# Eight-layer network of cross-attention, expert, local, multi-head and gated-expert layers

A Trainium2 kernel in raw Bass, and a series of changes to it. Each change is traced through the code, then its result is given.

The kernel runs eight layers over four blocks of 512 rows and keeps the residual in `X`. The tensor engine writes every product into one of six PSUM slots: two `WIDE`, two `SMALL` and two `ACC`. The class `Slots` gives each slot a made and a read semaphore; `start` waits until the slot's previous job has been read, and the reading engine raises that count. In an attention unit of eight steps the scalar engine turns scores into `Eexp`, the tensor engine sums values into `PV`, and the vector and scalar engines join, divide and add the result. Each engine runs its own stream, and the `hook` calls of the tensor, vector and scalar engines slip stages of the coming units and the tail of the previous attention unit between the steps.

## The inputs

The reference program's inputs, by name, type and shape:

~~~text
x: float32 [4, 512, 128]
ctx_1024: float32 [4, 77, 128]
condB_tau: float32 [4]
fside_BxS2_0: float32 [4, 77]
condB_pt: float32 [4]
_lenS2: int32 [4]
L0_xcond_Wq: float32 [128, 128]
L0_xcond_bq: float32 [128]
L0_xcond_Wk: float32 [128, 128]
L0_xcond_bk: float32 [128]
L0_xcond_Wv: float32 [128, 128]
L0_xcond_bv: float32 [128]
L0_xcond_Wo: float32 [128, 128]
L0_xcond_bo: float32 [128]
L0_ffn_router_w: float32 [128, 16]
L0_ffn_router_b: float32 [16]
L0_ffn_w1: float32 [16, 128, 256]
L0_ffn_b1: float32 [16, 256]
L0_ffn_w2: float32 [16, 256, 128]
L0_ffn_b2: float32 [16, 128]
L1_xcond_Wq: float32 [128, 128]
L1_xcond_bq: float32 [128]
L1_xcond_Wk: float32 [128, 128]
L1_xcond_bk: float32 [128]
L1_xcond_Wv: float32 [128, 128]
L1_xcond_bv: float32 [128]
L1_xcond_Wo: float32 [128, 128]
L1_xcond_bo: float32 [128]
L1_ffn_Wr: float32 [128, 8]
L1_ffn_br: float32 [8]
L1_ffn_W1: float32 [8, 128, 256]
L1_ffn_b1: float32 [8, 256]
L1_ffn_W2: float32 [8, 256, 128]
L1_ffn_b2: float32 [8, 128]
L2_xcond_W_a: float32 [128, 128]
L2_xcond_W_c: float32 [128, 256]
L2_ffn_in_proj_w: float32 [384, 128]
L2_ffn_in_proj_b: float32 [384]
L2_ffn_out_w: float32 [128, 128]
L2_ffn_out_b: float32 [128]
L2_ffn_ln1_g: float32 [128]
L2_ffn_ln1_b: float32 [128]
L2_ffn_router_w: float32 [8, 128]
L2_ffn_router_b: float32 [8]
L2_ffn_w1: float32 [8, 128, 128]
L2_ffn_b1: float32 [8, 128]
L2_ffn_w2: float32 [8, 128, 128]
L2_ffn_b2: float32 [8, 128]
L2_ffn_ln2_g: float32 [128]
L2_ffn_ln2_b: float32 [128]
L3_xcond_Wq: float32 [128, 128]
L3_xcond_bq: float32 [128]
L3_xcond_Wk: float32 [128, 128]
L3_xcond_bk: float32 [128]
L3_xcond_Wv: float32 [128, 128]
L3_xcond_bv: float32 [128]
L3_xcond_Wo: float32 [128, 128]
L3_xcond_bo: float32 [128]
L3_ffn_gate_w: float32 [16, 128]
L3_ffn_gate_bias: float32 [16]
L3_ffn_w1: float32 [16, 64, 128]
L3_ffn_w2: float32 [16, 128, 64]
L3_ffn_w3: float32 [16, 64, 128]
L3_ffn_ws1: float32 [64, 128]
L3_ffn_ws2: float32 [128, 64]
L3_ffn_ws3: float32 [64, 128]
~~~

## The kernel

This version passes the check below. Parts that the changes do not touch are left out, as marked.

~~~python
from contextlib import ExitStack
import numpy as np
import concourse.bass as bass
from concourse import mybir
from concourse.alu_op_type import AluOpType as ALU
F32 = mybir.dt.float32
BF16 = mybir.dt.bfloat16
U32 = mybir.dt.uint32
I32 = mybir.dt.int32
ACT = mybir.ActivationFunctionType
AX = mybir.AxisListType
P = 128
NB = 4
SQ = 512
TPB = SQ // P
NT = NB * TPB
SK = 77
CK = NB * SK
NH = 16
DK = P // NH
NG = 4
HPG = NH // NG
PAIRS = NH // 2
EPS = 1e-5
ATT_SCALE = float(np.float32(1.0) / np.sqrt(np.float32(DK)))
BIG = 1e30
WINDOW, DEV_POW, MASKED = 16.0, 128.0, 1e9
ATTN, MOE, LOCAL, MHA, GLU = "attn", "moe", "local", "mha", "glu"
LAYERS = [ATTN, MOE, ATTN, MOE, LOCAL, MHA, ATTN, GLU]
NL = len(LAYERS)
ATTN_NO = {0: 0, 2: 1, 6: 2}
EXPERTS = {1: 16, 3: 8, 5: 8, 7: 16}
HIDDEN_CHUNKS = {1: 2, 3: 2, 5: 1}
GLU_PAIRS = 9
ROWS = {}
ROWS_N = 0
# ... lines 37 to 41 left out
CONSTS = {}
CONSTS_N = 0
# ... lines 44 to 47 left out
COLS = {}
COLS_N = 0
# ... lines 50 to 53 left out
WIDE = ("wide0", "wide1")
SMALL = ("small0", "small1")
ACC = ("acc0", "acc1")
BANK = {"wide0": 0, "wide1": 2, "small0": 4, "small1": 5, "acc0": 6, "acc1": 7}
def num_row(h):
    return 32 * (h % 4) + 8 * ((h // 4) % 2) + 16 * (h // 8)
class Slots:
    def __init__(self, made, read):
        self.made, self.read = made, read
        self.uses = dict.fromkeys(BANK, 0)
        self.turn = {}
        self.where = {}
# ... lines 66 to 72 left out
    def before(self, job):
        slot, n = self.where[job]
        return (self.read[slot], n - 1) if n > 1 else None
    def is_made(self, job):
        slot, n = self.where[job]
        return self.made[slot], n
    def is_read(self, job):
        slot, n = self.where[job]
        return self.read[slot], n
    def bank(self, job):
        return BANK[self.where[job][0]]
def build(nc, A, out):
    with ExitStack() as ctx:
        def sb(name, shape, dt=F32):
            return ctx.enter_context(nc.sbuf_tensor("s_" + name, shape, dt))
        def sem(name):
            return ctx.enter_context(nc.semaphore(name))
        PS = ctx.enter_context(nc.psum_tensor("psum_all", [P, 8, 512], F32))
        X = sb("x_resid", [P, NT, P])
        XN = sb("x_normed", [P, NT, P])
        XT = sb("x_turned", [P, NB, SQ])
# ... lines 94 to 113 left out
        QKV = arena[:, 0:6144].rearrange("p (t s c) -> p t s c", t=NB, s=TPB)
        PROD = arena[:, 6144:8192]
        H5 = sb("h5", [P, NT, P])
        PV5 = w1[3][:, :, :].rearrange("p e c -> p (e c)")
        LCTX = w2[3][:, :, :, :].rearrange("p e c d -> p (e c d)").rearrange("p (t j d) -> p t j d", t=NB, j=TPB)
# ... lines 119 to 129 left out
        KB = spare[:, 1078:1078 + 3 * HPG * CK // 2].bitcast(BF16).rearrange("p (j h s) -> p j h s", j=3, h=HPG)
# ... lines 131 to 137 left out
        QS = 3
# ... lines 139 to 146 left out
        ES = 3
        HS = 3
# ... lines 149 to 153 left out
        LPT = T1[:, 0:2, :, :].rearrange("p a b c -> p (a b c)").bitcast(F32).rearrange("p (b c) -> p b c", b=NB)
        LS = (T2[:, 0:2, :, :].rearrange("p a b c -> p (a b c)").bitcast(F32)[:, 0:NB * TPB * SK]
              .rearrange("p (b i s) -> p b i s", b=NB, i=TPB))
        C = sb("combine", [P, NT, 16])
# ... lines 158 to 173 left out
        ident = consts[:, 0:128]
        def const(name, n=P):
            a, b = CONSTS[name]
            return consts[0:n, a:b]
        def row(name, n=P):
            a, b = ROWS[name]
            return rows[0:n, a:b]
        def col(name, j=0):
            a = COLS[name][0] + j
            return cols[:, a:a + 1]
# ... lines 184 to 228 left out
        units = [(L, b) for L in range(NL) for b in range(NB)]
        attn_units = [(L, b) for L, b in units if LAYERS[L] == ATTN]
        n_attn = {u: i for i, u in enumerate(attn_units)}
        moe_units = [(L, b) for L, b in units if LAYERS[L] in (MOE, MHA, GLU)]
        n_moe = {u: i for i, u in enumerate(moe_units)}
        exp_units = [u for u in moe_units if LAYERS[u[0]] == MOE]
        n_exp = {u: i for i, u in enumerate(exp_units)}
        def steps_of(L):
            return PAIRS if LAYERS[L] == ATTN else GLU_PAIRS if LAYERS[L] == GLU else EXPERTS[L]
        def following(u):
            L, b = u
            if b < NB - 1:
                return (L, b + 1)
            return (L + 1, 0) if L + 1 < NL and LAYERS[L + 1] not in (LOCAL, MHA) else None
        def after_next(u):
            L, b = u
            v = (L, b + 2) if b + 2 < NB else (L + 1, b + 2 - NB)
            return v if v[0] < NL and LAYERS[v[0]] == ATTN else None
        PLACES = {
            "pe": {"front": 1, "Q": 3, "M0": 0, "M1": 1, "M2": 2, "M3": 3, "MT": 5, "R": 3, "CT": 6},
            "dve": {"front": 0, "Q": 3, "M0": 0, "M1": 1, "M2": 2, "M3": 3, "MT": 3, "R": 3, "CT": 6},
            "act": {"front": 2, "Q": 3, "M0": 0, "M1": 0, "M2": 0, "M3": 0, "MT": 6, "R": 3, "CT": 7},
        }
        def plan(u, engine):
            todo = []
            v = following(u)
            if v:
                todo += [(stage, *v) for stage in (("M0", "M1", "M2", "M3", "MT") if LAYERS[v[0]] == ATTN
                                                   else ("front", "R", "CT"))]
            v = after_next(u)
            if v:
                todo += [(stage, *v) for stage in ("front", "Q")]
            todo = [(PLACES[engine][x[0]], *x) for x in todo]
            todo.sort(key=lambda x: x[0])
            return [(x[0] * steps_of(u[0]) // 8, *x[1:]) for x in todo]
        BEFORE = [("front", 0, 0), ("Q", 0, 0), ("front", 0, 1), ("Q", 0, 1)] + [
            (stage, 0, 0) for stage in ("M0", "M1", "M2", "M3", "MT")]
        norms = [("in", L, b) for stage, L, b in BEFORE if stage == "front"]
        for L, b in units:
            if LAYERS[L] == LOCAL:
                if b == 0:
                    norms += [("in", L, c) for c in range(NB)]
                continue
            if LAYERS[L] == MHA and b == 0:
                norms += [("in", L, c) for c in range(NB)] + [("ln1", L, c) for c in range(NB)]
            norms += [("in", *v) for _, stage, *v in plan((L, b), "dve") if stage == "front" and LAYERS[v[0]] != MHA]
            if LAYERS[L] == MHA:
                norms.append(("ln2", L, b))
        n_in = {x[1:]: i + 1 for i, x in enumerate(x for x in norms if x[0] == "in")}
        def values_summed(eng, n):
            u, p = divmod(n, PAIRS)
            g = p // 2
            if g % 2:
                eng.wait_ge(*slots.is_made(("PV", *attn_units[u], g // 2)))
            else:
                eng.wait_ge(s_pv, 2 * u + g // 2 + 1)
        def glu_summed(eng, n):
            b, p = divmod(n, GLU_PAIRS)
            if p < GLU_PAIRS - 1:
                eng.wait_ge(s_yglu, (GLU_PAIRS - 1) * b + p + 1)
            else:
                eng.wait_ge(*slots.is_made(("Y", 7, b)))
        block = ctx.enter_context(nc.Block())
        @block.tensor
        def _(pe):
            def start(job, kind):
                slots.take(job, kind)
                w = slots.before(job)
                if w:
                    pe.wait_ge(*w)
                return slots.bank(job)
            def finish(job, ins):
                ins.then_inc(slots.is_made(job)[0], 1)
            def have(job):
                pe.wait_ge(*slots.is_read(job))
            def turn(job, src, ready, value):
                pe.wait_ge(ready, value)
# ... lines 306 to 308 left out
                finish(job, mm)
            def front(L, b):
                turn(("T", L, b), XN[:, TPB * b:TPB * b + TPB, :], s_xn, n_in[L, b])
            def k_prep(a):
                pe.wait_ge(s_w["a"], 16 * 2)
                pe.wait_ge(s_c, 16 * 8)
                k = start(("K", a), SMALL)
                finish(("K", a), pe.matmul(PS[:, k, 0:CK], wattn[:, a, 1, :], ctxT[:, :], start=True, stop=True))
                k = start(("V", a), SMALL)
                for b in range(NB):
                    mm = pe.matmul(PS[0:SK, k, 128 * b:128 * b + 128], ctxT[:, SK * b:SK * b + SK],
                                   wattn[:, a, 2, :], start=True, stop=True)
                finish(("V", a), mm)
# ... lines 322 to 347 left out
            def attn_unit(L, b, hook):
                u = n_attn[L, b]
                def scores(p):
                    k = start(("S", L, b, p), WIDE)
                    for y in range(2):
                        h = 2 * p + y
                        keys = slice(SK * b, SK * b + SK)
                        pe.matmul(PS[0:SK, k + y, :], KS1[:, h, keys], T1[:, u % QS, h // HPG, :],
                                  start=True, stop=False)
                        mm = pe.matmul(PS[0:SK, k + y, :], KS2[:, h, keys], T2[:, u % QS, h // HPG, :],
                                       start=False, stop=True)
                    finish(("S", L, b, p), mm)
                have(("MT", L, b))
                pe.wait_ge(s_t2[u], 16 * 12)
                pe.wait_ge(s_v2, ATTN_NO[L] + 1)
                scores(0)
                scores(1)
                for p in range(PAIRS):
                    if p % 2:
                        g = p // 2
                        if g % 2 == 0:
                            k = start(("PV", L, b, g // 2), ACC)
                        have(("S", L, b, p - 1))
                        have(("S", L, b, p))
                        for j in range(HPG):
                            mm = pe.matmul(PS[32 * j:32 * j + 32, k, :], V2[:, b, HPG * g + j, :],
                                           Eexp[:, (PAIRS * u + p - 1 + j // 2) % ES, j % 2, :],
                                           start=(g % 2 == 0), stop=(g % 2 == 1))
                        if g % 2:
                            finish(("PV", L, b, g // 2), mm)
                        else:
                            mm.then_inc(s_pv, 1)
                    if p + 2 < PAIRS:
                        scores(p + 2)
                    hook(p)
            def attn_out(L, b):
                pe.wait_ge(s_prod, n_attn[L, b] + 1)
                k = start(("O", L, b), SMALL)
                for i in range(TPB):
                    mm = pe.matmul(PS[:, k, 128 * i:128 * i + 128], att[:, 5, 128 * i:128 * i + 128],
                                   wattn[:, ATTN_NO[L], 3, :], start=True, stop=True)
                finish(("O", L, b), mm)
            def route(L, b):
                have(("T2" if LAYERS[L] == MHA else "T", L, b))
                k = start(("R", L, b), SMALL)
                for i in range(TPB):
                    mm = pe.matmul(PS[:, k, 16 * i:16 * i + EXPERTS[L]], XT[:, b, 128 * i:128 * i + 128], rw[L],
                                   start=True, stop=True)
                finish(("R", L, b), mm)
            def turn_combine(L, b):
                n = n_moe[L, b]
# ... lines 399 to 407 left out
            def moe_unit(L, b, hook):
                E, NC = EXPERTS[L], HIDDEN_CHUNKS[L]
# ... lines 410 to 436 left out
            def glu_unit(L, b, hook):
# ... lines 438 to 449 left out
                for p in range(GLU_PAIRS):
# ... lines 451 to 463 left out
                    hook(p)
            def local_layer(L):
                for b in range(NB):
                    front(L, b)
# ... lines 468 to 499 left out
            def mha_layer(L):
                for b in range(NB):
                    front(L, b)
                pe.wait_ge(s_w["m5"], 16 * 3)
                for b in range(NB):
                    have(("T", L, b))
                    for i in range(TPB):
                        k = start(("QKV", b, i), SMALL)
                        finish(("QKV", b, i), pe.matmul(PS[:, k, 0:3 * P], XT[:, b, 128 * i:128 * i + 128],
                                                        win5[:, 0:3 * P], start=True, stop=True))
                pe.wait_ge(s_c5, TPB)
                for b in range(NB):
                    k = start(("AT", b), SMALL)
                    for i in range(TPB):
                        mm = pe.transpose(PS[:, k, 128 * i:128 * i + 128], LCTX[:, b, i, :], ident)
                    finish(("AT", b), mm)
                    have(("AT", b))
                    k = start(("AO", b), SMALL)
                    for i in range(TPB):
                        mm = pe.matmul(PS[:, k, 128 * i:128 * i + 128],
                                       hT[:, b % HS, b // HS, 128 * i:128 * i + 128],
                                       win5[:, 3 * P:4 * P], start=True, stop=True)
                    finish(("AO", b), mm)
                mha_front(L, 0)
                route(L, 0)
                turn_combine(L, 0)
            def mha_front(L, b):
                turn(("T2", L, b), H5[:, TPB * b:TPB * b + TPB, :], s_h5, b + 1)
            def stage_of(stage, L, b):
                if stage == "front":
                    (mha_front if LAYERS[L] == MHA else front)(L, b)
                elif stage == "Q":
                    project_q(L, b)
                elif stage == "MT":
                    turn_max(L, b)
                elif stage == "R":
                    route(L, b)
                elif stage == "CT":
                    turn_combine(L, b)
                else:
                    max_scores(L, b, int(stage[1]))
            k_prep(0)
            for x in BEFORE:
                stage_of(*x)
            for n, (L, b) in enumerate(units):
                if LAYERS[L] == LOCAL:
                    if b == 0:
                        local_layer(L)
                    continue
                if LAYERS[L] == MHA and b == 0:
                    mha_layer(L)
                todo = plan((L, b), "pe")
                prev = units[n - 1] if n and LAYERS[units[n - 1][0]] == ATTN else None
                def hook(step):
                    for at, *x in todo:
                        if at == step:
                            stage_of(*x)
                    if step == 3 and prev:
                        attn_out(*prev)
                    if step == 3 and (L, b) == (1, 2):
                        k_prep(1)
                    if step == 3 and (L, b) == (3, 1):
                        k_prep(2)
                {ATTN: attn_unit, MOE: moe_unit, MHA: moe_unit, GLU: glu_unit}[LAYERS[L]](L, b, hook)
        @block.vector
        def _(dve):
            count = [0] * (NL + 1)
            stage = [0]
            def link(ins):
                j = stage[0]
                count[j] += 1
                ins.then_inc(s_dve[j], 1)
                dve.wait_ge(s_dve[j], count[j])
            def made(job):
                dve.wait_ge(*slots.is_made(job))
                return slots.bank(job)
            def read(job, ins):
                ins.then_inc(slots.is_read(job)[0], 1)
            def settled(job):
                dve.wait_ge(*slots.is_read(job))
            def norm(which, L, b, src, dst, post=None):
                n = norms.index((which, L, b))
                if n >= 1:
# ... lines 583 to 598 left out
            def tiles(t, b):
                return t[:, TPB * b:TPB * b + TPB, :]
            def front(L, b):
                if L == 0:
                    dve.wait_ge(s_x[b], 16)
                norm("in", L, b, tiles(X, b), tiles(XN, b))
# ... lines 605 to 610 left out
            def k_prep(a):
                k = made(("K", a))
                read(("K", a), dve.tensor_scalar(kf[:, :], PS[:, k, 0:CK], col(f"bk{a}"), None, ALU.add))
                settled(("K", a))
                link(dve.tensor_copy(kparts[:, 0, :], kf[:, :]))
                link(dve.tensor_tensor(kr[:, :], kf[:, :], kparts[:, 0, :], ALU.subtract))
                link(dve.tensor_copy(kparts[:, 1, :], kr[:, :]))
                link(dve.tensor_tensor(kparts[:, 2, :], kr[:, :], kparts[:, 1, :], ALU.subtract))
                if a:
                    dve.wait_ge(s_ks[a - 1], 16 * 24)
                mask = const("head_mask")
                for j in range(3):
                    for h in range(HPG):
                        ins = dve.tensor_scalar(KB[:, j, h, :], kparts[:, j, :], mask[:, h:h + 1], None, ALU.mult)
                ins.then_inc(s_kb, 1)
                k = made(("V", a))
                dve.wait_ge(s_pool0, 3)
                v = PS[0:SK, k, :].rearrange("s (b h d) -> s b h d", b=NB, h=NH)
                bias = row(f"bv{a}", SK).rearrange("s (h d) -> s h d", h=NH)
                for half in range(2):
                    for sub in range(2):
                        hs = slice(8 * half + 4 * sub, 8 * half + 4 * sub + 4)
                        c0 = 16 * half + 8 * sub
                        for b in range(NB):
                            ins = dve.tensor_tensor(V2[:, b, hs, c0:c0 + DK], v[:, b, hs, :], bias[:, hs, :], ALU.add)
                read(("V", a), ins)
                settled(("V", a))
                dve.engine_nop().then_inc(s_v2, 1)
# ... lines 639 to 654 left out
            def max_scores(L, b, i):
# ... lines 656 to 658 left out
                for g in range(NG):
                    job = ("M", L, b, i, g)
                    k = made(job)
                    read(job, dve.tensor_reduce(nmx[:, u % 2, i, HPG * g:HPG * g + HPG],
                                                PS[:, k, 0:HPG * SK].rearrange("p (h s) -> p h s", h=HPG),
                                                AX.X, ALU.max, negate=True))
            def max_parts(L, b):
                u = n_attn[L, b]
                settled(("M", L, b, TPB - 1, NG - 2))
                settled(("M", L, b, TPB - 1, NG - 1))
                m = nmx[:, u % 2, :, :]
                link(dve.tensor_copy(nmxh[:, :, :], m))
                dve.tensor_copy(nmx2[:, u % 2, :, 0:NH], nmxh[:, :, :])
                dve.tensor_tensor(nmx2[:, u % 2, :, NH:2 * NH], m, nmxh[:, :, :], ALU.subtract).then_inc(s_nmx, 1)
            def join_heads(L, b):
                u = n_attn[L, b]
                low, high = const("low_rows"), const("high_rows")
                jb = ("PV", L, b, 1)
                settled(("PV", L, b, 0))
                k = made(jb)
                dve.scalar_tensor_tensor(att[:, 2, :], PS[:, k, :], low, att[:, 0, :], ALU.mult, ALU.add).then_inc(s_D, 1)
                read(jb, dve.scalar_tensor_tensor(att[:, 3, :], PS[:, k, :], high, att[:, 1, :], ALU.mult, ALU.add))
            def divide_heads(L, b):
                u = n_attn[L, b]
                settled(("PV", L, b, 1))
                dve.wait_ge(s_R, u + 1)
                link(dve.stream_shuffle(att[:, 0, :], att[:, 4, :], [(i + 16) % 32 for i in range(32)]))
                dve.tensor_tensor(att[:, 5, :], att[:, 3, :], att[:, 0, :], ALU.mult).then_inc(s_prod, 1)
            def add_out(L, b):
                k = made(("O", L, b))
                dve.wait_ge(s_bo, n_attn[L, b] + 1)
                x = tiles(X, b)
                read(("O", L, b), dve.tensor_tensor(x, PS[:, k, :].rearrange("p (i d) -> p i d", i=TPB), x, ALU.add))
                settled(("O", L, b))
            def spread(ap, n):
                return ap.unsqueeze(len(ap.shape)).to_broadcast(list(ap.shape) + [n])
            def over(ap, n):
                return ap.unsqueeze(1).to_broadcast([ap.shape[0], n] + list(ap.shape[1:]))
# ... lines 697 to 712 left out
            def logits_of(L, b):
                k = made(("R", L, b))
                E = EXPERTS[L]
# ... lines 716 to 719 left out
            def route_moe(L, b):
                E = EXPERTS[L]
# ... lines 722 to 736 left out
                link(dve.reciprocal(r1[:, 1, :], r1[:, 0, :]))
                dve.tensor_tensor(tiles(C, b)[:, :, 0:E], em, spread(r1[:, 1, :], E), ALU.mult).then_inc(s_cw, 1)
                dve.wait_ge(s_cw, n + 1)
            def route_mha(L, b):
                E = EXPERTS[L]
# ... lines 742 to 748 left out
            def route_glu(L, b):
                n = n_moe[L, b]
                dve.wait_ge(s_cw, n)
                dve.wait_ge(*slots.is_read(("R", L, b)))
                sig, s = r16[:, 0, :, :], r16[:, 1, :, :]
                link(dve.tensor_tensor(s, sig, over(row("rb7"), TPB), ALU.add))
# ... lines 755 to 782 left out
            def moe_unit(L, b, hook):
                dst = H5 if L == 5 else X
                E = EXPERTS[L]
# ... lines 786 to 823 left out
            def window_prep():
# ... lines 825 to 828 left out
                link(dve.tensor_scalar(st, pt, WINDOW, 0.0, ALU.subtract, ALU.max))
                link(dve.tensor_scalar(lrow[:, 3, :], pt, WINDOW, None, ALU.add))
                link(dve.tensor_tensor(en, lrow[:, 3, :], lf, ALU.min))
                io = const("iota77")
                for b in range(NB):
                    ins = dve.tensor_scalar(negm[:, b, :], io, st[:, b:b + 1], None, ALU.is_ge)
                link(ins)
                for b in range(NB):
                    ins = dve.scalar_tensor_tensor(keep[:, b, :], io, en[:, b:b + 1], negm[:, b, :], ALU.is_le, ALU.mult)
                link(ins)
                link(dve.tensor_scalar(negm[:, :, :], keep[:, :, :], MASKED, MASKED, ALU.mult, ALU.subtract))
                link(dve.tensor_scalar(gau[:, 0, :], row("pt", SK), const("iota_col", SK), None, ALU.subtract))
                dve.tensor_tensor(gau[:, 1, :], gau[:, 0, :], gau[:, 0, :], ALU.mult).then_inc(s_lg, 1)
            def local_layer(L):
                dve.wait_ge(s_ge, 1)
                for b in range(NB):
                    ins = dve.tensor_scalar(Gc[:, b, :], ctxN[:, b, :], gau[:, 2, b:b + 1], None, ALU.mult)
                ins.then_inc(s_gc, 1)
                for b in range(NB):
                    front(L, b)
                for b in range(NB):
                    k = made(("LS", b))
                    s = LS[:, b, :, :]
                    read(("LS", b), dve.tensor_tensor(s, PS[:, k, 0:TPB * SK].rearrange("p (i s) -> p i s", i=TPB),
                                                      over(keep[:, b, :], TPB), ALU.mult))
                    settled(("LS", b))
                    link(dve.tensor_tensor(s, s, over(negm[:, b, :], TPB), ALU.add))
                    link(dve.tensor_reduce(r1[:, 0, :], s, AX.X, ALU.max))
                    dve.tensor_tensor(s, s, spread(r1[:, 0, :], SK), ALU.subtract).then_inc(s_ls, 1)
                for b in range(NB):
                    s = LS[:, b, :, :]
                    dve.wait_ge(s_lx, b + 1)
                    link(dve.tensor_reduce(r1[:, 1, :], s, AX.X, ALU.add))
                    link(dve.reciprocal(r1[:, 2, :], r1[:, 1, :]))
                    dve.tensor_tensor(s, s, spread(r1[:, 2, :], SK), ALU.mult).then_inc(s_lp, 1)
                for b in range(NB):
                    dve.wait_ge(*slots.is_read(("LO", b)))
                    x = tiles(X, b)
                    link(dve.tensor_tensor(x, tiles(XN, b), x, ALU.add))
            def mha_layer(L):
                for b in range(NB):
                    front(L, b)
                for b in range(NB):
                    for i in range(TPB):
                        k = made(("QKV", b, i))
                        read(("QKV", b, i), dve.tensor_tensor(QKV[:, b, i, :], PS[:, k, 0:3 * P], row("in_b"), ALU.add))
                settled(("QKV", NB - 1, TPB - 1))
                settled(("QKV", NB - 1, TPB - 2))
                dve.engine_nop().then_inc(s_pin, 1)
                for j in range(TPB):
                    dve.wait_ge(s_p5, j + 1)
                    sc = m5[:, j % 2, 0, :]
                    link(dve.tensor_reduce(sc, PROD.rearrange("p (x d) -> p x d", d=DK), AX.X, ALU.add))
                    sc4 = sc.rearrange("p (t s h) -> p t s h", t=NB, s=NB)
                    mx = m5[:, j % 2, 1, 0:NB * NH].rearrange("p (t h) -> p t h", t=NB)
                    link(dve.tensor_reduce(mx, sc4.rearrange("p t s h -> p t h s"), AX.X, ALU.max))
                    for t in range(NB):
                        ins = dve.tensor_tensor(sc4[:, t, :, :], sc4[:, t, :, :], over(mx[:, t, :], NB), ALU.subtract)
                    ins.then_inc(s_s5, 1)
                    dve.wait_ge(s_e5, j + 1)
                    sm = m5[:, j % 2, 1, 64:128].rearrange("p (t h) -> p t h", t=NB)
                    rs = m5[:, j % 2, 1, 128:192].rearrange("p (t h) -> p t h", t=NB)
                    link(dve.tensor_reduce(sm, sc4.rearrange("p t s h -> p t h s"), AX.X, ALU.add))
                    link(dve.reciprocal(rs, sm))
                    for t in range(NB):
                        ins = dve.tensor_tensor(sc4[:, t, :, :], sc4[:, t, :, :], over(rs[:, t, :], NB), ALU.mult)
                    link(ins)
                    pv = PV5.rearrange("p (t s c) -> p t s c", t=NB, s=NB)
                    for t in range(NB):
                        for s in range(NB):
                            ins = dve.tensor_tensor(pv[:, t, s, :].rearrange("p (h d) -> p h d", h=NH),
                                                    spread(sc4[:, t, s, :], DK),
                                                    QKV[:, s, j, 2 * P:3 * P].rearrange("p (h d) -> p h d", h=NH), ALU.mult)
                    link(ins)
                    for t in range(NB):
                        ins = dve.tensor_reduce(LCTX[:, t, j, :], pv[:, t, :, :].rearrange("p s c -> p c s"), AX.X, ALU.add)
                    ins.then_inc(s_c5, 1)
                    dve.wait_ge(s_c5, j + 1)
                for b in range(NB):
                    k = made(("AO", b))
                    h = tiles(H5, b)
                    read(("AO", b), dve.tensor_tensor(h, PS[:, k, :].rearrange("p (i d) -> p i d", i=TPB), tiles(XN, b), ALU.add))
                    settled(("AO", b))
                    link(dve.tensor_tensor(h, h, over(row("out_b"), TPB), ALU.add))
                    norm("ln1", L, b, h, h)
                    link(dve.tensor_tensor(h, h, over(row("ln1_g"), TPB), ALU.mult))
                    dve.tensor_tensor(h, h, over(row("ln1_b"), TPB), ALU.add).then_inc(s_h5, 1)
                    dve.wait_ge(s_h5, b + 1)
                route_mha(L, 0)
            def stage_of(stage, L, b):
                if stage == "front":
                    if LAYERS[L] != MHA:
                        front(L, b)
                elif stage == "Q":
                    split_q(L, b)
                elif stage == "MT":
                    max_parts(L, b)
                elif stage == "R":
                    {MOE: route_moe, MHA: route_mha, GLU: route_glu}[LAYERS[L]](L, b)
                elif stage != "CT":
                    max_scores(L, b, int(stage[1]))
            stage[0] = NL
            dve.wait_ge(s_c, 16 * 8)
            dve.memset(KS1[96:128, :, :], 0.0).then_inc(s_ones, 1)
            dve.tensor_copy(KS2[96:128, :, :], spread(const("pick_head")[96:128, :], CK)).then_inc(s_ones, 1)
            dve.tensor_copy(pick7[:, :], XN[0:64, 0:GLU_PAIRS, :].rearrange("p a b -> p (a b)")).then_inc(s_ones, 1)
            link(dve.tensor_scalar(tscale[:, :], row("tau"), ATT_SCALE, None, ALU.mult))
            delta_parts()
            link(dve.memset(g8[:, :, :], -3e38))
# ... lines 938 to 941 left out
                stage_of(*x)
            for n, (L, b) in enumerate(units):
                stage[0] = L
                if LAYERS[L] == LOCAL:
                    if b == 0:
                        local_layer(L)
                    continue
                if LAYERS[L] == MHA and b == 0:
                    mha_layer(L)
                todo = plan((L, b), "dve")
                prev = units[n - 1] if n and LAYERS[units[n - 1][0]] == ATTN else None
                if prev:
                    join_heads(*prev)
                def hook(step):
                    for at, *x in todo:
                        if at == step:
                            stage_of(*x)
                    if step == 1 and prev:
                        divide_heads(*prev)
                    if step == 4 and prev:
                        add_out(*prev)
                    if step == 3 and (L, b) == (1, 2):
                        k_prep(1)
                    if step == 3 and (L, b) == (3, 1):
                        k_prep(2)
                    if step == 3 and (L, b) == (3, 2):
                        window_prep()
                if LAYERS[L] == ATTN:
                    for p in range(PAIRS):
                        hook(p)
                else:
                    {MOE: moe_unit, MHA: moe_unit, GLU: glu_unit}[LAYERS[L]](L, b, hook)
        @block.scalar
        def _(act):
            chain = [0]
            def made(job):
                act.wait_ge(*slots.is_made(job))
                return slots.bank(job)
            def read(job, ins):
                ins.then_inc(slots.is_read(job)[0], 1)
            def move(job, dst, src):
                k = made(job)
                read(job, nc.scalar.copy(dst, src(k)))
            def front(L, b):
                move(("T", L, b), XT[:, b, :], lambda k: PS[:, k, :])
            def place_max(L, b):
                u = n_attn[L, b]
                move(("MT", L, b), T2[96:128, u % QS, :, :],
                     lambda k: PS[0:2 * NH, k, :].unsqueeze(1).to_broadcast([2 * NH, NG, SQ]))
            def attn_unit(L, b, hook):
                u = n_attn[L, b]
                for p in range(PAIRS):
                    k = made(("S", L, b, p))
                    if PAIRS * u + p >= ES:
                        values_summed(act, PAIRS * u + p - ES)
                    read(("S", L, b, p), nc.scalar.activation(Eexp[:, (PAIRS * u + p) % ES, :, :], PS[0:SK, k:k + 2, :], ACT.Exp))
                    hook(p)
            def part_heads(L, b):
                u = n_attn[L, b]
                k = made(("PV", L, b, 0))
                if u:
                    act.wait_ge(s_prod, u)
                nc.scalar.mul(att[:, 0, :], PS[:, k, :], const("high_rows"))
                read(("PV", L, b, 0), nc.scalar.mul(att[:, 1, :], PS[:, k, :], const("low_rows")))
            def invert_sums(L, b):
                u = n_attn[L, b]
                act.wait_ge(s_D, u + 1)
                chain[0] += 1
                nc.scalar.activation(att[:, 4, :], att[:, 2, :], ACT.Ln).then_inc(s_actc, 1)
                act.wait_ge(s_actc, chain[0])
                nc.scalar.activation(att[:, 4, :], att[:, 4, :], ACT.Exp, scale=-1.0).then_inc(s_R, 1)
            def route(L, b):
                E = EXPERTS[L]
                if LAYERS[L] == GLU:
                    act.wait_ge(s_cw, n_moe[L, b])
                    k = made(("R", L, b))
                    read(("R", L, b), nc.scalar.activation(r16[:, 0, :, :], PS[:, k, 0:16 * TPB].rearrange("p (i e) -> p i e", i=TPB),
                                                           ACT.Sigmoid))
                elif LAYERS[L] == MOE:
                    act.wait_ge(s_lr, n_exp[L, b] + 1)
                    nc.scalar.activation(r16[:, 2, :, 0:E], r16[:, 0, :, 0:E], ACT.Exp).then_inc(s_le, 1)
            def turn_combine(L, b):
                if LAYERS[L] == GLU:
                    move(("CT", L, b), cT7[:, b % 2, :], lambda k: PS[0:64, k, :])
                else:
                    move(("CT", L, b), cT[0:EXPERTS[L], b % 2, :], lambda k: PS[0:EXPERTS[L], k, :])
            def moe_unit(L, b, hook):
                E, NC = EXPERTS[L], HIDDEN_CHUNKS[L]
                for e in range(E):
                    k = made(("H", L, b, e))
                    n = E * b + e
                    if n >= HS:
                        act.wait_ge(*slots.is_made(("Y", L, (n - HS) // E, (n - HS) % E)))
                    for c in range(NC):
                        ins = nc.scalar.activation(hT[:, n % HS, c, :], PS[:, k + c, :], ACT.Relu if L == 3 else ACT.Gelu,
# ... lines 1037 to 1039 left out
            def glu_unit(L, b, hook):
                for p in range(GLU_PAIRS):
                    n = GLU_PAIRS * b + p
                    k = made(("H", L, b, p))
                    if n >= 3:
                        m = n - 3
                        act.wait_ge(*slots.is_read(("CB", L, m // GLU_PAIRS, m % GLU_PAIRS)))
                    nc.scalar.activation(gl[:, n % 3, 0, :], PS[:, k, :], ACT.Silu).then_inc(s_sil, 1)
                    hook(p)
            def local_layer(L):
                act.wait_ge(s_lg, 1)
                nc.scalar.activation(gau[:, 2, :], gau[:, 1, :], ACT.Exp, scale=-1.0 / DEV_POW).then_inc(s_ge, 1)
                for b in range(NB):
                    front(L, b)
                move(("E4",), Eloc, lambda k: PS[:, k, 0:CK])
                for b in range(NB):
                    act.wait_ge(s_ls, b + 1)
                    nc.scalar.activation(LS[:, b, :, :], LS[:, b, :, :], ACT.Exp).then_inc(s_lx, 1)
                for b in range(NB):
                    move(("LT", b), LPT[0:SK, b, :], lambda k: PS[0:SK, k, :])
                for b in range(NB):
                    move(("LC", b), hT[:, b % HS, b // HS, :], lambda k: PS[:, k, :])
                for b in range(NB):
                    k = made(("LO", b))
                    read(("LO", b), nc.scalar.activation(XN[:, TPB * b:TPB * b + TPB, :],
                                                         PS[:, k, :].rearrange("p (i d) -> p i d", i=TPB), ACT.Tanh))
            def mha_layer(L):
                for b in range(NB):
                    front(L, b)
                for j in range(TPB):
                    act.wait_ge(s_s5, j + 1)
                    sc = m5[:, j % 2, 0, :]
                    nc.scalar.activation(sc, sc, ACT.Exp, scale=ATT_SCALE).then_inc(s_e5, 1)
                for b in range(NB):
                    move(("AT", b), hT[:, b % HS, b // HS, :], lambda k: PS[:, k, :])
                move(("T2", L, 0), XT[:, 0, :], lambda k: PS[:, k, :])
                turn_combine(L, 0)
            def stage_of(stage, L, b):
                if stage == "front":
                    move(("T2" if LAYERS[L] == MHA else "T", L, b), XT[:, b, :], lambda k: PS[:, k, :])
                elif stage == "MT":
                    place_max(L, b)
                elif stage == "R":
                    route(L, b)
                elif stage == "CT":
                    turn_combine(L, b)
            for x in BEFORE:
                stage_of(*x)
            for n, (L, b) in enumerate(units):
                if b == 0 and L:
                    if LAYERS[L - 1] == ATTN:
                        values_summed(act, PAIRS * n_attn[L - 1, NB - 1] + PAIRS - 1)
                    elif LAYERS[L - 1] in (MOE, MHA):
                        act.wait_ge(*slots.is_made(("Y", L - 1, NB - 1, EXPERTS[L - 1] - 1)))
                if LAYERS[L] == LOCAL:
                    if b == 0:
                        local_layer(L)
                    continue
                if LAYERS[L] == MHA and b == 0:
                    mha_layer(L)
                todo = plan((L, b), "act")
                prev = units[n - 1] if n and LAYERS[units[n - 1][0]] == ATTN else None
                def hook(step):
                    for at, *x in todo:
                        if at == step:
                            stage_of(*x)
                    if step == 0 and prev:
                        invert_sums(*prev)
                    if step == 5 and LAYERS[L] == ATTN:
                        part_heads(L, b)
                {ATTN: attn_unit, MOE: moe_unit, MHA: moe_unit, GLU: glu_unit}[LAYERS[L]](L, b, hook)
        @block.gpsimd
        def _(pool):
            pool.memset(mhalf[:, :], -0.5).then_inc(s_pool0, 1)
            pool.memset(V2[:, :, :, :], 0.0).then_inc(s_pool0, 1)
            pool.wait_ge(s_pool0, 2)
            for half in range(2):
                for sub in range(2):
                    h0, c0 = 8 * half + 4 * sub, 16 - 16 * half + 8 * sub
                    for b in range(NB):
                        ins = pool.memset(V2[:, b, h0:h0 + 4, c0:c0 + DK], 1.0)
            ins.then_inc(s_pool0, 1)
            pool.memset(T1[96:128, :, :, :], 1.0).then_inc(s_pool0, 1)
            pool.wait_ge(s_pool0, 4)
            pool.wait_ge(s_c, 16 * 8)
            for n, (which, L, b) in enumerate(norms):
                if (which, L, b) == ("ln1", 5, 0):
                    pool.wait_ge(s_pin, 1)
# ... lines 1128 to 1136 left out
                pool.wait_ge(s_stat, n + 1)
                pool.tensor_scalar(vare[:, n % 2, :], mv[:, n % 2, :, 1], EPS, None, ALU.add).then_inc(s_vare, 1)
                pool.wait_ge(s_vare, n + 1)
                pool.tensor_tensor(rstd[:, n % 2, :], vare[:, n % 2, :], mhalf[:, :], ALU.pow).then_inc(s_rstd, 1)
# ... lines 1141 to 1146 left out
        def _(sp):
# ... lines 1148 to 1183 left out
            for L in (1, 3, 5):
                sp.dma_start(w1[L][:, :, :] if L > 1 else w1[L], A[f"w1_{L}"]).then_inc(s_w[f"m{L}"], 16)
                sp.dma_start(w2[L][:, :, :, :] if L > 1 else w2[L], A[f"w2_{L}"]).then_inc(s_w[f"m{L}"], 16)
                sp.dma_start(b2[L][:, :], A[f"b2_{L}"]).then_inc(s_w[f"m{L}"], 16)
            sp.dma_start(wloc[:, :, :], A["wloc"]).then_inc(s_w["loc"], 16)
# ... lines 1189 to 1202 left out
            for b in range(NB):
                sp.wait_ge(*slots.is_read(("Y", 7, b)))
                sp.dma_start(od[:, TPB * b:TPB * b + TPB, :], X[:, TPB * b:TPB * b + TPB, :]).then_inc(s_out, 16)
            sp.wait_ge(s_out, 16 * NB)
# ... lines 1207 to 1209 left out
    def put(name, v):
        a, b = CONSTS[name]
        c[:, a:b] = v
# ... lines 1213 to 1227 left out
def lay_out(i):
    f = {k: np.asarray(v) for k, v in i.items()}
    A = {}
# ... lines 1231 to 1270 left out
def kernel(**inputs):
# ... lines 1272 to 1277 left out
    args = {k[3:]: nc.dram_tensor(k, v.shape, _mybir.dt.from_np(v.dtype), kind="ExternalInput").ap()
            for k, v in arrays.items()}
    out = nc.dram_tensor("out_0", (NB * SQ, P), F32, kind="ExternalOutput").ap()
# ... lines 1281 to 1284 left out
~~~

## The check

Each version is built for the chip and then run in the instruction-level simulator with its race detector on. The run must end, and the outputs must be finite and agree with the reference within bounds. A version can fail by a data race (a PSUM bank conflict among them), a semaphore race, a deadlock, NaN or inf, wrong values, a read of memory that it has not written, or a refusal by the build. The simulator fills memory that was never written with NaN and refuses most reads of bytes that still belong to an earlier tile.

## Change 1, to the kernel above

~~~diff
--- before.py
+++ after.py
@@ -277,11 +277,11 @@
         n_in = {x[1:]: i + 1 for i, x in enumerate(x for x in norms if x[0] == "in")}
         def values_summed(eng, n):
             u, p = divmod(n, PAIRS)
-            g = p // 2
-            if g % 2:
-                eng.wait_ge(*slots.is_made(("PV", *attn_units[u], g // 2)))
+            half = PAIRS // 2
+            if p % half == half - 1:
+                eng.wait_ge(*slots.is_made(("PV", *attn_units[u], p // half)))
             else:
-                eng.wait_ge(s_pv, 2 * u + g // 2 + 1)
+                eng.wait_ge(s_pv, (PAIRS - 2) * u + p - p // half + 1)
         def glu_summed(eng, n):
             b, p = divmod(n, GLU_PAIRS)
             if p < GLU_PAIRS - 1:
@@ -363,20 +363,18 @@
                 scores(0)
                 scores(1)
                 for p in range(PAIRS):
-                    if p % 2:
-                        g = p // 2
-                        if g % 2 == 0:
-                            k = start(("PV", L, b, g // 2), ACC)
-                        have(("S", L, b, p - 1))
-                        have(("S", L, b, p))
-                        for j in range(HPG):
-                            mm = pe.matmul(PS[32 * j:32 * j + 32, k, :], V2[:, b, HPG * g + j, :],
-                                           Eexp[:, (PAIRS * u + p - 1 + j // 2) % ES, j % 2, :],
-                                           start=(g % 2 == 0), stop=(g % 2 == 1))
-                        if g % 2:
-                            finish(("PV", L, b, g // 2), mm)
-                        else:
-                            mm.then_inc(s_pv, 1)
+                    if p % (PAIRS // 2) == 0:
+                        k = start(("PV", L, b, p // (PAIRS // 2)), ACC)
+                    have(("S", L, b, p))
+                    for y in range(2):
+                        h = 2 * p + y
+                        j, sub = h % 4, (h // 4) % 2
+                        mm = pe.matmul(PS[32 * j:32 * j + 32, k, :], V2[:, b, h, :],
+                                       Eexp[:, (PAIRS * u + p) % ES, y, :], start=(sub == 0), stop=(sub == 1))
+                    if p % (PAIRS // 2) == PAIRS // 2 - 1:
+                        finish(("PV", L, b, p // (PAIRS // 2)), mm)
+                    else:
+                        mm.then_inc(s_pv, 1)
                     if p + 2 < PAIRS:
                         scores(p + 2)
                     hook(p)
~~~

The change issues each pair's two value matmuls at its own step instead of four per odd step, taking the `PV` slot at the first step of each half, and renumbers `s_pv` in `values_summed`. Two things are to be checked: whether the `s_pv` counts in `values_summed` match the increments of `attn_unit`, and whether the `start` flags by `sub` clear each 32-partition quadrant exactly once per half.

With `PAIRS` of 8, steps 3 and 7 end in `finish(("PV", L, b, p // (PAIRS // 2)), mm)` and steps 0, 1, 2, 4, 5 and 6 in `mm.then_inc(s_pv, 1)`, six increments per unit. In `values_summed`, `half` is 4, so `p` of 3 and 7 wait on the made semaphore of half 0 or 1. For the others `p - p // half + 1` gives 1, 2, 3, 4, 5 and 6 on top of 6u. Each wait names its own step's increment. Matmuls complete in program order, as the Trainium skill's page "TensorE: Matmul & The Clock Gate" states, so the second matmul's increment covers the first.

In half 0, steps 0 and 1 hold heads 0 to 3, with `j` 0 to 3 and `sub` 0. Steps 2 and 3 hold heads 4 to 7, the same `j`, and `sub` 1. Half 1 repeats this with heads 8 to 15. Per the Trainium skill's page "PSUM — Partial Sum Buffer", a starting matmul clears only the quadrants it writes. Each quadrant is therefore cleared once, then accumulated into once.

Verdict: it passes the check.

Result: the version passed the check.

## Change 2, on top of change 1

~~~diff
--- before.py
+++ after.py
@@ -244,23 +244,19 @@
             L, b = u
             v = (L, b + 2) if b + 2 < NB else (L + 1, b + 2 - NB)
             return v if v[0] < NL and LAYERS[v[0]] == ATTN else None
-        PLACES = {
-            "pe": {"front": 1, "Q": 3, "M0": 0, "M1": 1, "M2": 2, "M3": 3, "MT": 5, "R": 3, "CT": 6},
-            "dve": {"front": 0, "Q": 3, "M0": 0, "M1": 1, "M2": 2, "M3": 3, "MT": 3, "R": 3, "CT": 6},
-            "act": {"front": 2, "Q": 3, "M0": 0, "M1": 0, "M2": 0, "M3": 0, "MT": 6, "R": 3, "CT": 7},
-        }
-        def plan(u, engine):
+        def plan(u):
             todo = []
             v = following(u)
-            if v:
-                todo += [(stage, *v) for stage in (("M0", "M1", "M2", "M3", "MT") if LAYERS[v[0]] == ATTN
-                                                   else ("front", "R", "CT"))]
+            if v and LAYERS[v[0]] == ATTN:
+                todo += [(at, stage, *v) for at, stage in zip(B_AT, ("M0", "M1", "M2", "M3", "MT"))]
+            elif v:
+                todo += [(at, stage, *v) for at, stage in zip((0, 3, 5), ("front", "R", "CT"))]
             v = after_next(u)
             if v:
-                todo += [(stage, *v) for stage in ("front", "Q")]
-            todo = [(PLACES[engine][x[0]], *x) for x in todo]
+                todo += [(at, stage, *v) for at, stage in zip(A_AT, ("front", "Q"))]
             todo.sort(key=lambda x: x[0])
             return [(x[0] * steps_of(u[0]) // 8, *x[1:]) for x in todo]
+        B_AT, A_AT = (0, 1, 2, 3, 5), (5, 6)
         BEFORE = [("front", 0, 0), ("Q", 0, 0), ("front", 0, 1), ("Q", 0, 1)] + [
             (stage, 0, 0) for stage in ("M0", "M1", "M2", "M3", "MT")]
         norms = [("in", L, b) for stage, L, b in BEFORE if stage == "front"]
@@ -271,7 +267,7 @@
                 continue
             if LAYERS[L] == MHA and b == 0:
                 norms += [("in", L, c) for c in range(NB)] + [("ln1", L, c) for c in range(NB)]
-            norms += [("in", *v) for _, stage, *v in plan((L, b), "dve") if stage == "front" and LAYERS[v[0]] != MHA]
+            norms += [("in", *v) for _, stage, *v in plan((L, b)) if stage == "front" and LAYERS[v[0]] != MHA]
             if LAYERS[L] == MHA:
                 norms.append(("ln2", L, b))
         n_in = {x[1:]: i + 1 for i, x in enumerate(x for x in norms if x[0] == "in")}
@@ -546,13 +542,13 @@
                     continue
                 if LAYERS[L] == MHA and b == 0:
                     mha_layer(L)
-                todo = plan((L, b), "pe")
+                todo = plan((L, b))
                 prev = units[n - 1] if n and LAYERS[units[n - 1][0]] == ATTN else None
                 def hook(step):
                     for at, *x in todo:
                         if at == step:
                             stage_of(*x)
-                    if step == 3 and prev:
+                    if step == 2 and prev:
                         attn_out(*prev)
                     if step == 3 and (L, b) == (1, 2):
                         k_prep(1)
@@ -671,8 +667,11 @@
             def join_heads(L, b):
                 u = n_attn[L, b]
                 low, high = const("low_rows"), const("high_rows")
-                jb = ("PV", L, b, 1)
-                settled(("PV", L, b, 0))
+                ja, jb = ("PV", L, b, 0), ("PV", L, b, 1)
+                k = made(ja)
+                dve.tensor_scalar(att[:, 0, :], PS[:, k, :], high, None, ALU.mult)
+                read(ja, dve.tensor_scalar(att[:, 1, :], PS[:, k, :], low, None, ALU.mult))
+                settled(ja)
                 k = made(jb)
                 dve.scalar_tensor_tensor(att[:, 2, :], PS[:, k, :], low, att[:, 0, :], ALU.mult, ALU.add).then_inc(s_D, 1)
                 read(jb, dve.scalar_tensor_tensor(att[:, 3, :], PS[:, k, :], high, att[:, 1, :], ALU.mult, ALU.add))
@@ -946,7 +945,7 @@
                     continue
                 if LAYERS[L] == MHA and b == 0:
                     mha_layer(L)
-                todo = plan((L, b), "dve")
+                todo = plan((L, b))
                 prev = units[n - 1] if n and LAYERS[units[n - 1][0]] == ATTN else None
                 if prev:
                     join_heads(*prev)
@@ -994,13 +993,6 @@
                         values_summed(act, PAIRS * u + p - ES)
                     read(("S", L, b, p), nc.scalar.activation(Eexp[:, (PAIRS * u + p) % ES, :, :], PS[0:SK, k:k + 2, :], ACT.Exp))
                     hook(p)
-            def part_heads(L, b):
-                u = n_attn[L, b]
-                k = made(("PV", L, b, 0))
-                if u:
-                    act.wait_ge(s_prod, u)
-                nc.scalar.mul(att[:, 0, :], PS[:, k, :], const("high_rows"))
-                read(("PV", L, b, 0), nc.scalar.mul(att[:, 1, :], PS[:, k, :], const("low_rows")))
             def invert_sums(L, b):
                 u = n_attn[L, b]
                 act.wait_ge(s_D, u + 1)
@@ -1095,7 +1087,7 @@
                     continue
                 if LAYERS[L] == MHA and b == 0:
                     mha_layer(L)
-                todo = plan((L, b), "act")
+                todo = plan((L, b))
                 prev = units[n - 1] if n and LAYERS[units[n - 1][0]] == ATTN else None
                 def hook(step):
                     for at, *x in todo:
@@ -1103,8 +1095,6 @@
                             stage_of(*x)
                     if step == 0 and prev:
                         invert_sums(*prev)
-                    if step == 5 and LAYERS[L] == ATTN:
-                        part_heads(L, b)
                 {ATTN: attn_unit, MOE: moe_unit, MHA: moe_unit, GLU: glu_unit}[LAYERS[L]](L, b, hook)
         @block.gpsimd
         def _(pool):
~~~

The change gives all engines one `plan`, moves `attn_out` to step 2, and has `join_heads` read both `PV` halves on the vector engine in place of `part_heads`. Two things are to be checked: whether `join_heads` has `att[:, 0, :]` and `att[:, 1, :]` complete before it reads them, and whether `SMALL` slots are read by `add_out` and `max_scores` in an order that lets the tensor engine proceed.

`join_heads` issues the `tensor_scalar` into `att[:, 0, :]`, then the one into `att[:, 1, :]`, which carries the read increment of `ja`. `settled(ja)` waits for that increment before either `scalar_tensor_tensor`. The Trainium skill's page "VectorE: DVE Perf Modes" says that a semaphore or one intervening op removes a stale same-engine read, and both lie behind the first write. This place holds.

In unit (0, 1) the tensor engine's step 2 issues the four `M2` jobs and then `attn_out`, which takes a `SMALL` slot for `("O", 0, 0)`. Its step 3 issues the four `M3` jobs. The vector engine reads `M2` at step 2, `M3` at step 3, and `O` only under `if step == 4 and prev:`.

`SMALL` has two slots, used in turn. `M3` with `g` 0 takes the slot beside `O`; `g` 1 needs the slot of `O`, so `start` waits until `O` is read. The vector engine reads `g` 0 and then waits in `max_scores` for `g` 1 to be made. Its read of `O` stands behind that wait. Neither engine moves again.

Verdict: it deadlocks.

Result: the version deadlocked.

~~~text
DeadlockException: Deadlock detected!
simulate(): machine quiescent with 28 timeline(s) still parked — deadlock:
  core 0 I-321: parked on DeviceAcquire { device: Engine { engine: PE, component: WAIT_STAGE }, role: OTHER, parts: DeviceParts { mask: 65535, mode: 0 } }
  core 0 I-321: parked on SemWait { wait: SyncWait { sync_type: semaphore, id: 108, ant_name: Some("read_small0"), wait_mode: sem_ge_imm, wait_value: Some(28), wait_reg: None }, receive_overhead_ns: 29 }
  core 0 I-323: parked on DeviceAcquire { device: Engine { engine: PE, component: WAIT_STAGE }, role: OTHER, parts: DeviceParts { mask: 65535, mode: 0 } }
  core 0 I-325: parked on DeviceAcquire { device: Engine { engine: PE, component: WAIT_STAGE }, role: OTHER, parts: DeviceParts { mask: 65535, mode: 0 } }
[cut]
~~~

## Change 3, on top of change 1

~~~diff
--- before.py
+++ after.py
@@ -244,23 +244,19 @@
             L, b = u
             v = (L, b + 2) if b + 2 < NB else (L + 1, b + 2 - NB)
             return v if v[0] < NL and LAYERS[v[0]] == ATTN else None
-        PLACES = {
-            "pe": {"front": 1, "Q": 3, "M0": 0, "M1": 1, "M2": 2, "M3": 3, "MT": 5, "R": 3, "CT": 6},
-            "dve": {"front": 0, "Q": 3, "M0": 0, "M1": 1, "M2": 2, "M3": 3, "MT": 3, "R": 3, "CT": 6},
-            "act": {"front": 2, "Q": 3, "M0": 0, "M1": 0, "M2": 0, "M3": 0, "MT": 6, "R": 3, "CT": 7},
-        }
-        def plan(u, engine):
+        def plan(u):
             todo = []
             v = following(u)
-            if v:
-                todo += [(stage, *v) for stage in (("M0", "M1", "M2", "M3", "MT") if LAYERS[v[0]] == ATTN
-                                                   else ("front", "R", "CT"))]
+            if v and LAYERS[v[0]] == ATTN:
+                todo += [(at, stage, *v) for at, stage in zip(B_AT, ("M0", "M1", "M2", "M3", "MT"))]
+            elif v:
+                todo += [(at, stage, *v) for at, stage in zip((0, 3, 5), ("front", "R", "CT"))]
             v = after_next(u)
             if v:
-                todo += [(stage, *v) for stage in ("front", "Q")]
-            todo = [(PLACES[engine][x[0]], *x) for x in todo]
+                todo += [(at, stage, *v) for at, stage in zip(A_AT, ("front", "Q"))]
             todo.sort(key=lambda x: x[0])
             return [(x[0] * steps_of(u[0]) // 8, *x[1:]) for x in todo]
+        B_AT, A_AT = (0, 1, 2, 3, 5), (5, 6)
         BEFORE = [("front", 0, 0), ("Q", 0, 0), ("front", 0, 1), ("Q", 0, 1)] + [
             (stage, 0, 0) for stage in ("M0", "M1", "M2", "M3", "MT")]
         norms = [("in", L, b) for stage, L, b in BEFORE if stage == "front"]
@@ -271,7 +267,7 @@
                 continue
             if LAYERS[L] == MHA and b == 0:
                 norms += [("in", L, c) for c in range(NB)] + [("ln1", L, c) for c in range(NB)]
-            norms += [("in", *v) for _, stage, *v in plan((L, b), "dve") if stage == "front" and LAYERS[v[0]] != MHA]
+            norms += [("in", *v) for _, stage, *v in plan((L, b)) if stage == "front" and LAYERS[v[0]] != MHA]
             if LAYERS[L] == MHA:
                 norms.append(("ln2", L, b))
         n_in = {x[1:]: i + 1 for i, x in enumerate(x for x in norms if x[0] == "in")}
@@ -546,13 +542,13 @@
                     continue
                 if LAYERS[L] == MHA and b == 0:
                     mha_layer(L)
-                todo = plan((L, b), "pe")
+                todo = plan((L, b))
                 prev = units[n - 1] if n and LAYERS[units[n - 1][0]] == ATTN else None
                 def hook(step):
                     for at, *x in todo:
                         if at == step:
                             stage_of(*x)
-                    if step == 3 and prev:
+                    if step == 2 and prev:
                         attn_out(*prev)
                     if step == 3 and (L, b) == (1, 2):
                         k_prep(1)
@@ -671,8 +667,11 @@
             def join_heads(L, b):
                 u = n_attn[L, b]
                 low, high = const("low_rows"), const("high_rows")
-                jb = ("PV", L, b, 1)
-                settled(("PV", L, b, 0))
+                ja, jb = ("PV", L, b, 0), ("PV", L, b, 1)
+                k = made(ja)
+                dve.tensor_scalar(att[:, 0, :], PS[:, k, :], high, None, ALU.mult)
+                read(ja, dve.tensor_scalar(att[:, 1, :], PS[:, k, :], low, None, ALU.mult))
+                settled(ja)
                 k = made(jb)
                 dve.scalar_tensor_tensor(att[:, 2, :], PS[:, k, :], low, att[:, 0, :], ALU.mult, ALU.add).then_inc(s_D, 1)
                 read(jb, dve.scalar_tensor_tensor(att[:, 3, :], PS[:, k, :], high, att[:, 1, :], ALU.mult, ALU.add))
@@ -946,7 +945,7 @@
                     continue
                 if LAYERS[L] == MHA and b == 0:
                     mha_layer(L)
-                todo = plan((L, b), "dve")
+                todo = plan((L, b))
                 prev = units[n - 1] if n and LAYERS[units[n - 1][0]] == ATTN else None
                 if prev:
                     join_heads(*prev)
@@ -954,9 +953,9 @@
                     for at, *x in todo:
                         if at == step:
                             stage_of(*x)
-                    if step == 1 and prev:
+                    if step == 0 and prev:
                         divide_heads(*prev)
-                    if step == 4 and prev:
+                    if step == 2 and prev:
                         add_out(*prev)
                     if step == 3 and (L, b) == (1, 2):
                         k_prep(1)
@@ -994,13 +993,6 @@
                         values_summed(act, PAIRS * u + p - ES)
                     read(("S", L, b, p), nc.scalar.activation(Eexp[:, (PAIRS * u + p) % ES, :, :], PS[0:SK, k:k + 2, :], ACT.Exp))
                     hook(p)
-            def part_heads(L, b):
-                u = n_attn[L, b]
-                k = made(("PV", L, b, 0))
-                if u:
-                    act.wait_ge(s_prod, u)
-                nc.scalar.mul(att[:, 0, :], PS[:, k, :], const("high_rows"))
-                read(("PV", L, b, 0), nc.scalar.mul(att[:, 1, :], PS[:, k, :], const("low_rows")))
             def invert_sums(L, b):
                 u = n_attn[L, b]
                 act.wait_ge(s_D, u + 1)
@@ -1095,7 +1087,7 @@
                     continue
                 if LAYERS[L] == MHA and b == 0:
                     mha_layer(L)
-                todo = plan((L, b), "act")
+                todo = plan((L, b))
                 prev = units[n - 1] if n and LAYERS[units[n - 1][0]] == ATTN else None
                 def hook(step):
                     for at, *x in todo:
@@ -1103,8 +1095,6 @@
                             stage_of(*x)
                     if step == 0 and prev:
                         invert_sums(*prev)
-                    if step == 5 and LAYERS[L] == ATTN:
-                        part_heads(L, b)
                 {ATTN: attn_unit, MOE: moe_unit, MHA: moe_unit, GLU: glu_unit}[LAYERS[L]](L, b, hook)
         @block.gpsimd
         def _(pool):
~~~

The change gives all engines one `plan`, moves `attn_out`, `divide_heads` and `add_out` to steps 2, 0 and 2, and replaces `part_heads` with vector reads in `join_heads`. Two things are to be checked: whether `add_out` and `max_scores` read the `SMALL` slots in the order the tensor engine takes them, and whether `invert_sums` can raise `s_R` without work queued behind `divide_heads`.

At step 2 the tensor engine issues the four `M2` jobs and then `attn_out`; at step 3 it issues the four `M3` jobs. The vector engine's `hook` runs `todo` first, so it reads `M2`, then runs `add_out` at step 2, then reads `M3` at step 3. With two `SMALL` slots used in turn, `M3` with `g` 1 needs the slot of `O`, and the read of `O` is ahead of every `M3` read in the vector stream. `attn_out` itself waits on `s_prod`, which `divide_heads` raises at step 0. The two orders agree.

`divide_heads` waits for `s_R`, raised by `invert_sums` in the scalar engine's `hook(0)`. That needs `s_D`, which `join_heads` raises before the vector engine's `hook(0)`. Ahead of it, in an attention unit, stands the exponential of pair 0, whose scores come from `scores(0)` before the tensor engine's loop, and whose `Eexp` slot was freed by pair 5 of the previous unit. In the first unit of an expert or gated layer the first activation stands there, with `n` of 0 and so no wait for an earlier one. Where the following unit is not an attention unit, its `front` also sits at 0, and the vector engine issues it ahead of `divide_heads`. Nothing behind `divide_heads` is needed.

Verdict: it passes the check.

Result: the version passed the check.
